# A change to a kernel

A Trainium2 kernel in raw Bass. Each change is traced through the code before it is run; then its result is given, and at the end why.

## The inputs

The reference program's inputs, by name, type and shape:

~~~text
x: float32 [8, 512, 512]
ctx_768: float32 [8, 512, 384]
L0_xattn_Wv: float32 [256, 512]
L0_xattn_bv: float32 [256]
L0_xattn_Wt: float32 [256, 384]
L0_xattn_bt: float32 [256]
L0_ffn_w1: float32 [2048, 512]
L0_ffn_conv_w: float32 [2048, 1, 3]
L0_ffn_conv_b: float32 [2048]
L0_ffn_w2: float32 [512, 2048]
L1_xattn_w_q: float32 [512, 512]
L1_xattn_b_q: float32 [512]
L1_xattn_w_k: float32 [384, 512]
L1_xattn_b_k: float32 [512]
L1_xattn_w_v: float32 [384, 512]
L1_xattn_b_v: float32 [512]
L1_xattn_w_o: float32 [512, 512]
L1_xattn_b_o: float32 [512]
L1_ffn_W_r: float32 [512, 512]
L1_ffn_W_k: float32 [512, 512]
L1_ffn_W_v: float32 [512, 512]
L1_ffn_mu_r: float32 [512]
L1_ffn_mu_k: float32 [512]
~~~

## The kernel

This version passes the check below. Parts that the changes do not touch are left out, as marked.

~~~python
from contextlib import ExitStack
import numpy as np
import concourse.bass as bass
from concourse import mybir
F32 = mybir.dt.float32
F16 = mybir.dt.float16
BF16 = mybir.dt.bfloat16
ALU = mybir.AluOpType
ACT = mybir.ActivationFunctionType
AX = mybir.AxisListType
P = 128
B, S, D = 8, 512, 512
DC, H0, F = 384, 256, 2048
NH, DH = 16, 32
TT = S // P
KD, KC, KH, KF = D // P, DC // P, H0 // P, F // P
NG = 4
# ... lines 18 to 20 left out
WS = 64.0
MROW = 3 * DH
MS = 64.0
class Tally:
    def __init__(self, sem, per, by=1, credited=None):
        self.sem, self.per, self.by = sem, per, by
        if credited is not None:
            credited.append(self)
    def count(self, b, k):
        return b * (self.per * self.by) + k * self.by + 1
    def wait(self, eng, b, k):
        n = self.count(b, k)
        if isinstance(n, int) and n <= 1:
            return
        eng.wait_ge(self.sem, n)
        if not isinstance(n, int) and eng.engine in (mybir.EngineType.Pool, mybir.EngineType.DVE, mybir.EngineType.SP):
            eng.nop(nofuse=True)
def program(nc, x_d, ctx_d, wv_d, bv_d, wt_d, bt_d, w1_d, cw_d, cb_d, w2_d,
            wq_d, bq_d, wk_d, bk_d, wvv_d, bvv_d, wo_d, bo_d, wr_d, wkk_d, wvo_d, mur_d, muk_d, out_d):
    with ExitStack() as ctx:
        X = ctx.enter_context(nc.sbuf_tensor("X", [P, B * TT * D], F32))
        ident = ctx.enter_context(nc.sbuf_tensor("ident", [P, P], F32))
        ones = ctx.enter_context(nc.sbuf_tensor("ones", [P, P], F32))
        mhalf = ctx.enter_context(nc.sbuf_tensor("mhalf", [P, TT], F32))
        banks = [ctx.enter_context(nc.psum_tensor(f"bank{i}", [P, 512], F32)) for i in range(8)]
        def tile(b, q):
            return X[:, bass.ds(b * (TT * D) + q * D, D)]
        wsum = ctx.enter_context(nc.sbuf_tensor("wsum", [P, 2 * B], F32))
        env = dict(nc=nc, wsum=wsum, X=X, ident=ident, ones=ones, mhalf=mhalf, banks=banks, tile=tile)
# ... lines 50 to 61 stand in the diff
            cosine_attention(env, x_d, ctx_d, wv_d, bv_d, wt_d, bt_d, raw, w1_d, w2_d)
            ternary_ffn(env, raw, w1_d, cw_d, cb_d, w2_d, ctx_d, wq_d, wk_d)
        softmax_attention(env, ctx_d, bq_d, bk_d, wvv_d, bvv_d, wo_d, bo_d, wr_d, wkk_d, mur_d, muk_d)
        channel_mix(env, wvo_d, out_d)
def credit(nc, tallies, done=()):
    with nc.Block() as block:
        @block.sync
        def _(e):
            for t in tallies:
                e.sem_inc(t.sem, 1 + (t.per * t.by if t in done else 0))
def norm_tools(env, a, sem, tally, load=None, parts=False):
    nc, X, tile = env["nc"], env["X"], env["tile"]
# ... lines 74 to 84 left out
    def normalise(e, b, tiles=range(TT)):
# ... lines 86 to 88 left out
        for q in tiles:
            e.tensor_scalar(z[:, q, :], tile(b, q), mv[:, q, 0:1], rstd[:, q:q + 1],
                            ALU.subtract, ALU.mult).then_inc(s_z.sem, 1)
# ... lines 92 to 96 left out
    def pool(e, b):
# ... lines 98 to 101 left out
        e.tensor_tensor(rstd[:, :], ve[:, :], env["mhalf"][:, :], ALU.pow).then_inc(s_rstd.sem, 1)
    def chunk(e, b, c, bank, src=None):
        for q in range(TT):
            last = e.transpose(bank[:, q * P:(q + 1) * P], (src or z)[:, q, c * P:(c + 1) * P], env["ident"][:, :])
# ... lines 106 to 114 left out
def load_split(items, s_raw, s_hi, s_lo):
    def sync(e, which=range(len(items))):
        for n in which:
            src, stage, hi, lo = items[n]
            e.dma_start(stage.rearrange("p (c n) -> p c n", n=src.shape[2]), src).then_inc(s_raw[n], 16)
    def scalar(e, which=range(len(items))):
        for n in which:
            src, stage, hi, lo = items[n]
            e.wait_ge(s_raw[n], 16)
            e.activation(hi, stage, ACT.Copy, scale=WS).then_inc(s_hi, 1)
    def vector(e, which=range(len(items))):
        for n in which:
            src, stage, hi, lo = items[n]
            e.wait_ge(s_hi, n + 1)
            e.scalar_tensor_tensor(lo, stage, WS, hi, ALU.mult, ALU.subtract).then_inc(s_lo, 1)
# ... lines 130 to 133 left out
def cosine_attention(env, x_d, ctx_d, wv_d, bv_d, wt_d, bt_d, raw, w1_d, w2_d):
    nc, X, tile, banks, ident, ones = (env[k] for k in ("nc", "X", "tile", "banks", "ident", "ones"))
    with ExitStack() as ctx:
        sb = lambda n, shape, dt=F32: ctx.enter_context(nc.sbuf_tensor("a_" + n, shape, dt))
        sem = lambda n: ctx.enter_context(nc.semaphore("a_" + n))
        a = dict(st=sb("st", [P, TT, 6]), mv=sb("mv", [P, TT, 2]), ve=sb("ve", [P, TT]), rstd=sb("rstd", [P, TT]),
                 z=env["z"])
        zh, zl, cf, ch, cl = (env[k] for k in ("zh", "zl", "cf", "ch", "cl"))
# ... lines 142 to 148 stand in the diff
        w, y = sb("w", [P, 2, S]), sb("y", [P, 2, S])
        z, mv, rstd = a["z"], a["mv"], a["rstd"]
        T, PB, NT, NV, DB = banks[0:2] + banks[6:8], banks[2:4], banks[4], banks[5], banks[6:8] + banks[2:4]
        credited = []
        tally = lambda n, per, by=1: Tally(sem(n), per, by, credited)
        s_x, s_cf = tally("x", 1, 16), tally("cf", 1, 16)
        s_hi, s_lo, s_bias, s_const, s_ws = (sem(n) for n in ("hi", "lo", "bias", "const", "ws"))
        s_raw, s_next = [sem(f"raw{i}") for i in range(2)], [sem(f"next{i}") for i in range(2)]
        s_zh, s_zl = tally("zh", KD), tally("zl", KD)
        s_ch, s_cl = tally("ch", 1), tally("cl", 1)
        s_proj, s_pf, s_sq = tally("proj", 2 * KH), tally("pf", 2 * KH), tally("sq", 2 * KH)
        s_ph, s_pl = tally("ph", 2 * KH), tally("pl", 2 * KH)
        s_norm, s_root, s_rec = tally("norm", 2), tally("root", 2), tally("rec", 2)
        s_nmr = tally("nmr", 2)
# ... lines 163 to 169 stand in the diff
            s_raw, s_hi, s_lo)
        def steps(e, step):
            step(0, False)
            batches(e, 1, B - 1, lambda b: step(b, False))
            step(B - 1, True)
        credit(nc, credited)
        block = ctx.enter_context(nc.Block())
        @block.sync
        def _(e):
            e.dma_start(X[:, 0:TT * D].rearrange("p (q d) -> p q d", d=D),
                        x_d[0:S, :].rearrange("(q p) d -> p q d", p=P)).then_inc(s_x.sem, 16)
            e.dma_start(cf[:, :, :], ctx_d[0:DC, :].rearrange("(c p) s -> p c s", p=P)).then_inc(s_cf.sem, 16)
            ws(e)
            e.dma_start(bias[:, 0:KH], bv_d).then_inc(s_bias, 16)
            e.dma_start(bias[:, KH:2 * KH], bt_d).then_inc(s_bias, 16)
            def body(b):
# ... lines 186 to 188 left out
                s_cl.wait(e, b, 0)
                e.dma_start(cf[:, :, :], ctx_d[bass.ds(b * DC, DC), :].rearrange("(c p) s -> p c s", p=P))\
                    .then_inc(s_cf.sem, 16)
            batches(e, 1, B, body)
        @block.gpsimd
        def _(e):
            e.memset(ident[:, :], 0.0).then_inc(s_const, 1)
            e.memset(ones[:, :], 1.0).then_inc(s_const, 1)
            e.memset(env["mhalf"][:, :], -0.5).then_inc(s_const, 1)
# ... lines 198 to 200 left out
            def context(b):
                s_ch.wait(e, b, 1)
                e.tensor_tensor(cl[:, :, :], cf[:, :, :], ch[:, :, :], ALU.subtract).then_inc(s_cl.sem, 1)
            def split(b, i):
# ... lines 205 to 208 left out
                e.tensor_tensor(pl[:, m, :], pf[:, m, :], ph[:, m, :], ALU.subtract).then_inc(s_pl.sem, 1)
# ... lines 210 to 213 left out
            def centre(b):
                s_rstd.wait(e, b, 1)
                e.tensor_tensor(nmr[:, :], mv[:, :, 0], rstd[:, :], ALU.mult).then_inc(s_nmr.sem, 1)
                s_nmr.wait(e, b, 1)
                e.tensor_scalar(nmr[:, :], nmr[:, :], -1.0, None, ALU.mult).then_inc(s_nmr.sem, 1)
            ln_p(e, 0)
            centre(0)
            context(0)
# ... lines 222 to 234 left out
        def _(e):
            def high(b, c):
                s_proj.wait(e, b, 0)
                s_T.wait(e, b, c + 1)
                e.activation(zh[:, c, :], T[c][:, :], ACT.Copy).then_inc(s_zh.sem, 1)
            def project(b, i):
# ... lines 241 to 251 left out
                e.activation(ph[:, m, :], pf[:, m, :], ACT.Copy).then_inc(s_ph.sem, 1)
# ... lines 253 to 257 left out
            def context(b):
                s_cf.wait(e, b, 1)
                s_proj.wait(e, b, KH - 2 * KH)
                e.activation(ch[:, :, :], cf[:, :, :], ACT.Copy).then_inc(s_ch.sem, 1)
# ... lines 262 to 294 left out
        def _(e):
            def low(b, c):
                s_zh.wait(e, b, c + 1)
                e.tensor_tensor(zl[:, c, :], T[c][:, :], zh[:, c, :], ALU.subtract).then_inc(s_zl.sem, 1)
# ... lines 299 to 315 left out
            def weigh(b, q):
# ... lines 317 to 319 left out
                e.tensor_tensor(y[:, q % 2, :], DB[q][:, :], w[:, q % 2, :], ALU.mult).then_inc(s_y.sem, 1)
# ... lines 321 to 346 left out
        def _(e):
            e.wait_ge(s_const, 4)
            def project(b, i):
                m = order[i]
                v = m < KH
                if i == 0:
                    s_cl.wait(e, b, 1)
                if i == KH:
                    s_zl.wait(e, b, KD)
# ... lines 356 to 359 left out
                k, wh, wl, ih, il = (KD, wvh, wvl, zh, zl) if v else (KC, wth, wtl, ch, cl)
# ... lines 361 to 366 left out
            def norms_t(b):
                s_w.wait(e, b, 0)
                s_sq.wait(e, b, KH)
                for m in range(KH):
                    last = e.matmul(NT[:, :], ones[:, :], sq[:, KH + m, :], start=(m == 0), stop=(m == KH - 1))
                last.then_inc(s_norm.sem, 1)
            def norms_v(b, tiles):
                if tiles[0] == 0:
                    s_sq.wait(e, b, 2 * KH)
                for q in tiles:
                    for m in range(KH):
                        last = e.matmul(NV[:, q:q + 1], sq[:, m, q * P:(q + 1) * P], ones[:, 0:1],
                                        start=(m == 0), stop=(m == KH - 1))
                if tiles[-1] == TT - 1:
                    last.then_inc(s_norm.sem, 1)
            def dots(b, q):
                s_pl.wait(e, b, 2 * KH)
                s_y.wait(e, b, 0)
                for m in range(KH):
                    rows = slice(q * P, (q + 1) * P)
                    e.matmul(DB[q][:, :], ph[:, m, rows], ph[:, KH + m, :], start=(m == 0), stop=False)
                    e.matmul(DB[q][:, :], ph[:, m, rows], pl[:, KH + m, :], start=False, stop=False)
                    last = e.matmul(DB[q][:, :], pl[:, m, rows], ph[:, KH + m, :], start=False, stop=(m == KH - 1))
                last.then_inc(s_dot.sem, 1)
            def transposed(b, c, prev=None):
                if c == 0:
                    s_z.wait(e, b, TT)
                if prev is not None and c < 2:
                    s_zl.wait(e, prev, c + 1)
# ... lines 396 to 400 left out
            e.wait_ge(s_lo, 2)
            def step(b, last):
                for i in range(2 * KH):
# ... lines 404 to 414 left out
def ternary_ffn(env, raw, w1_d, cw_d, cb_d, w2_d, ctx_d, wq_d, wk_d):
    nc, X, banks, ident, ones = (env[k] for k in ("nc", "X", "banks", "ident", "ones"))
    tile = lambda b, q: env["tile"](0 if isinstance(b, int) and b == B else b, q)
    with ExitStack() as ctx:
        sb = lambda n, shape, dt=F32: ctx.enter_context(nc.sbuf_tensor("f_" + n, shape, dt))
        sem = lambda n: ctx.enter_context(nc.semaphore("f_" + n))
        credited = []
        tally = lambda n, per, by=1: Tally(sem(n), per, by, credited)
# ... lines 423 to 442 stand in the diff
        am2, q2, s2, rs2 = sb("am2", [P, TT]), sb("q2", [P, TT]), sb("s2", [P, TT]), sb("rs2", [P, 2, TT])
        slot32 = lambda x, k: env[x][:, 2 * k * S:2 * (k + 1) * S].bitcast(F32)
        part, top, s2b = slot32("cx", 2), slot32("cx", 6), slot32("cx", 7)
        NY, NTP = 4, 3
        ORDER = tuple(range(NG, KF)) + tuple(range(NG))
# ... lines 448 to 450 left out
        GROUPS = ((0, NG), (NG, 14), (14, KF))
# ... lines 452 to 454 left out
        y = [slot32("wkv", 4), slot32("wkv", 5), slot32("cx", 0), slot32("cx", 1)]
        t = env["cx"][:, 2 * KC * S:4 * KC * S].bitcast(F32).rearrange("p (n s) -> p n s", s=S)
        wsum, wm, wr = sb("wsum", [P, 2]), sb("wm", [P, 2]), sb("wr", [P, 2])
        nround, round_c, shift = sb("nround", [P, 1]), sb("round", [P, 1]), sb("shift", [P, 1])
        ident16, nshift, w2sum = sb("ident16", [P, P], F16), sb("nshift", [P, P], F16), sb("w2sum", [P, D], F16)
        HB, AB, OB = banks[0:3], banks[3], banks[4:8]
        NHB = len(HB)
        s_wd, s_ws, s_wp, s_wm, s_wt, s_wq, s_c = (sem(n) for n in ("wd", "ws", "wp", "wm", "wt", "wq", "c"))
        s_zh, s_zl = tally("zh", KD), tally("zl", KD)
        s_am, s_r1, s_r2 = tally("am", 3), tally("r1", TT), tally("r2", TT)
        s_h, s_y, s_c1, s_g = (tally(n, KF) for n in ("h", "y", "c1", "g"))
        s_t, s_c3, s_pk = tally("t", KF), tally("c3", KF), tally("pk", 2 * len(GROUPS) - 1)
        s_aT, s_am2, s_rs2, s_bc, s_s2b = (tally(n, k) for n, k in
                                                 (("aT", 1), ("am2", 3), ("rs2", 1), ("bc", 1), ("s2b", 1)))
        s_u, s_gq = tally("u", KF), tally("gq", KF - len(BY_ACT))
        s_nmr, s_ga = tally("nmr", 2), tally("ga", len(BY_ACT))
        s_l2, s_res = tally("l2", KF + TT - 1), tally("res", TT)
        s_tm = sem("tm")
        stats, moments, normalise, ln_p, chunk, ln_t, s_T, s_z, s_rstd = norm_tools(dict(env, tile=tile), a, sem, tally, parts=True)
# ... lines 474 to 480 left out
        in_step = lambda when, j: [r for r in range(KF) if when(r) == j]
# ... lines 482 to 488 left out
        def slot(e, b, r):
            if r < NQ:
                s_l2.wait(e, b - 1, r + NQ + 1 if r + NQ + 1 < KF else s_l2.per)
# ... lines 492 to 504 left out
        def _(e):
# ... lines 506 to 508 left out
            s_h.wait(e, B - 1, KF)
            for r, d in ((raw_q, wq_d), (raw_k, wk_d)):
                e.dma_start(r.rearrange("p (c n) -> p c n", n=D), d.rearrange("(c p) n -> p c n", p=P)).then_inc(s_wd, 16)
            e.wait_ge(s_wd, 64)
            s_g.wait(e, B - 1, KF)
            s_pk.wait(e, B - 1, s_pk.per)
            e.dma_start(cf, ctx_d[0:DC, :].rearrange("(c p) s -> p c s", p=P)).then_inc(s_wd, 16)
        @block.gpsimd
        def _(e):
            e.memset(nround[:, :], -ROUND).then_inc(s_c, 1)
            e.memset(round_c[:, :], ROUND).then_inc(s_c, 1)
            e.memset(shift[:, :], RAISE).then_inc(s_c, 1)
            e.memset(nshift[:, :], -SHIFT).then_inc(s_c, 1)
            def scaled(b, odd, r):
# ... lines 523 to 525 left out
                e.tensor_tensor(o, o, s2b[:, :], ALU.mult).then_inc(s_u.sem, 1)
# ... lines 527 to 531 left out
            def centre(b):
                s_rstd.wait(e, b, 1)
                e.tensor_tensor(nmr[:, :], mv[:, :, 0], rstd[:, :], ALU.mult).then_inc(s_nmr.sem, 1)
                s_nmr.wait(e, b, 1)
                e.tensor_scalar(nmr[:, :], nmr[:, :], -1.0, None, ALU.mult).then_inc(s_nmr.sem, 1)
            def step(b, odd, has_a, has_c, ahead, ahead2, extra=False):
                for j in range(KF):
                    if has_c:
                        for r in in_step(lambda r: SCALED[r] - KF, j):
# ... lines 541 to 551 left out
            centre(1)
            steps(e, step)
            for r in (12, 13, 14, 15):
                scaled(B - 2, 0, r)
            s_s2b.wait(e, B - 1, 1)
# ... lines 557 to 567 stand in the diff
                s_h.wait(e, b - 1, 0)
                s_T.wait(e, b, c + 1)
                e.activation(zh(odd, c), bank[:, :], ACT.Copy).then_inc(s_zh.sem, 1)
            def middle(b, odd, j):
                s_g.wait(e, b, j - NY + 1)
                s_h.wait(e, b, j + 1)
                e.activation(y[j % NY], hb(odd, j), ACT.Identity, bias=cb[:, j:j + 1],
                             scale=cwm[:, 3 * j + 1:3 * j + 2]).then_inc(s_y.sem, 1)
            def late(b, odd, j):
                s_c3.wait(e, b, j + 1 - NTP if odd or j >= NTP else min(j - 1, 0))
                e.activation(t[:, (j + odd) % NTP, 0:S - 1], hb(odd, j)[:, 1:S], ACT.Copy,
                             scale=cwm[:, 3 * j + 2:3 * j + 3]).then_inc(s_t.sem, 1)
# ... lines 580 to 591 left out
            def rescaled(b, q):
                s_am.wait(e, b, 3)
                e.activation(z[:, q, :], z[:, q, :], ACT.Identity, scale=s1[:, q:q + 1], bias=round_c[:, 0:1])\
                    .then_inc(s_r1.sem, 1)
            def normalised(b, q):
                s_nmr.wait(e, b, 2)
                s_T.wait(e, b, 0)
                e.activation(z[:, q, :], tile(b, q), ACT.Identity, bias=nmr[:, q:q + 1], scale=rstd[:, q:q + 1])\
                    .then_inc(s_z.sem, 1)
            def spread_out(b):
                s_u.wait(e, b, 0)
                s_bc.wait(e, b, 1)
                e.activation(s2b[:, :], AB[:, :], ACT.Copy).then_inc(s_s2b.sem, 1)
            def settled(n, i):
                e.wait_ge(s_wt, 2 * (KD * n + i + 1))
                r, q = ((w1raw, w1q), (w2raw, w2q))[n]
                last = e.activation(q[:, i * F:(i + 1) * F], r[:, i * F:(i + 1) * F], ACT.Identity, bias=nround[:, 0:1])
                if i == KD - 1:
                    last.then_inc(s_wq, 1)
            def step(b, odd, has_a, has_c, ahead, ahead2, extra=False):
                for j in range(KF):
                    mine = []
                    if has_c:
                        mine += [(b - 2, odd, r) for r in in_step(lambda r: act_step(r) - KF, j) if on_act(r)]
# ... lines 616 to 623 left out
                    elif has_a:
                        silu(b - 1, 1 - odd, KF - 2 + j, has_c)
# ... lines 626 to 631 left out
                    if has_a and not has_c and j == 1:
                        e.wait_ge(s_ws, 2)
                        e.activation(w2sum[:, :], AB[:, :], ACT.Copy).then_inc(s_wq, 1)
# ... lines 635 to 643 left out
            e.wait_ge(s_c, 4)
            e.activation(ident16[:, :], ident[:, :], ACT.Copy).then_inc(s_c, 1)
# ... lines 646 to 658 left out
            e.wait_ge(s_wq, 1)
            steps(e, step)
            silu(B - 1, 1, KF - 2, True)
            silu(B - 1, 1, KF - 1, True)
            for r in (10, 11, 12, 14):
                whole(B - 2, 0, r)
            spread_out(B - 1)
            e.wait_ge(s_wd, 64)
            s_T.wait(e, B, KD)
# ... lines 668 to 679 stand in the diff
                slot(e, B - 1, r)
                e.activation(gq[:, r % NQ, :], o, ACT.Identity, bias=shift[:, 0:1]).then_inc(s_ga.sem, 1)
        @block.vector
        def _(e):
            def weight_scales():
                e.tensor_reduce(wsum[:, :], env["wsum"][:, :].rearrange("p (b i) -> p i b", i=2), AX.X, ALU.add)\
                    .then_inc(s_ws, 1)
                e.wait_ge(s_wp, 1)
                e.tensor_scalar(wm[:, :], HB[0][:, 0:2], 1.0 / (F * D), 1e-5, ALU.mult, ALU.max).then_inc(s_wm, 1)
# ... lines 689 to 692 left out
                e.tensor_scalar(cwm[:, :], cw[:, :], wm[:, 0:1], None, ALU.mult).then_inc(s_wm, 2)
            def ratio(n, i):
                piece = raw[n][:, i * F:(i + 1) * F]
                e.tensor_scalar(piece, piece, wr[:, n:n + 1], 1.0, ALU.mult, ALU.min).then_inc(s_wt, 1)
            def ternary(n, i):
                piece = raw[n][:, i * F:(i + 1) * F]
# ... lines 699 to 703 left out
            def token_scales(b):
# ... lines 705 to 707 left out
                e.tensor_scalar(rs1[:, :], am[:, :], 1e-5, 1.0 / 127.0, ALU.max, ALU.mult).then_inc(s_am.sem, 1)
                s_am.wait(e, b, 2)
                e.reciprocal(s1[:, :], rs1[:, :]).then_inc(s_am.sem, 1)
            def rescale(b, q):
                s_r1.wait(e, b, q + 1)
                e.tensor_scalar(z[:, q, :], z[:, q, :], ROUND, rs1[:, q:q + 1], ALU.subtract, ALU.mult)\
                    .then_inc(s_r2.sem, 1)
            def low(b, odd, c, bank):
                s_zh.wait(e, b, c + 1)
                e.tensor_tensor(zl(odd, c), bank[:, :], zh(odd, c), ALU.subtract).then_inc(s_zl.sem, 1)
# ... lines 718 to 721 left out
            def taps(b, odd, j):
# ... lines 723 to 725 left out
                e.scalar_tensor_tensor(o[:, 1:S], h[:, 0:S - 1], cwm[:, 3 * j:3 * j + 1], o[:, 1:S],
                                       ALU.mult, ALU.add).then_inc(s_c1.sem, 1)
# ... lines 728 to 741 left out
            def scales(b):
# ... lines 743 to 746 left out
                e.tensor_scalar(q2[:, :], am2[:, :], 1e-5, 1.0 / 127.0, ALU.max, ALU.mult).then_inc(s_am2.sem, 1)
# ... lines 748 to 750 left out
            def residual(b, odd, q):
                s_rs2.wait(e, b, 1)
                s_l2.wait(e, b, KF + q)
                e.scalar_tensor_tensor(tile(b, q), OB[q][:, :], rs2[:, odd, q:q + 1], tile(b, q),
                                       ALU.mult, ALU.add).then_inc(s_res.sem, 1)
# ... lines 756 to 816 left out
            e.wait_ge(s_wq, 1)
# ... lines 818 to 827 left out
            for n, r in enumerate(mine):
                o = g(1, ORDER[r])
                e.tensor_tensor(o, o, s2b[:, :], ALU.mult).then_inc(s_tm, 1)
# ... lines 831 to 842 left out
        def _(e):
            def linear1(b, odd, j):
                if j == 0:
                    s_zl.wait(e, b, KD)
# ... lines 847 to 872 left out
            def linear2(b, r, split=False):
                if r == 0:
                    s_res.wait(e, b, 0)
                    if split:
                        s_zl.wait(e, b + 2, KD)
# ... lines 878 to 887 left out
            def step(b, odd, has_a, has_c, ahead, ahead2, extra=False):
                for j in range(KF):
# ... lines 890 to 896 left out
                    if not has_a and j == 15:
                        e.wait_ge(s_wq, 2)
                        s_zl.wait(e, b + 1, 1)
# ... lines 900 to 903 left out
                    if has_a and j == 4:
                        if not has_c:
                            e.wait_ge(s_wq, 3)
# ... lines 907 to 915 left out
            for c in range(KD):
                s_zl.wait(e, 0, max(c - 1, 0))
                chunk(e, 0, c, first_bank(c))
            e.wait_ge(s_wq, 1)
# ... lines 920 to 923 left out
            for r in range(13, KF):
# ... lines 925 to 928 left out
            for r in range(KF):
# ... lines 930 to 934 left out
def softmax_attention(env, ctx_d, bq_d, bk_d, wv_d, bv_d, wo_d, bo_d, wr_d, wkk_d, mur_d, muk_d):
    nc, X, tile, banks, ident, ones = (env[k] for k in ("nc", "X", "tile", "banks", "ident", "ones"))
# ... lines 937 to 953 left out
    with ExitStack() as ctx:
        sb = lambda n, shape, dt=F32: ctx.enter_context(nc.sbuf_tensor("s_" + n, shape, dt))
        sem = lambda n: ctx.enter_context(nc.semaphore("s_" + n))
        credited = []
        tally = lambda n, per, by=1: Tally(sem(n), per, by, credited)
# ... lines 959 to 961 left out
        zz, cx, wq, wkv, mu, omu = (env[k] for k in ("zz", "cx", "wq", "wkv", "mu", "omu"))
        rows_of, zh, zl, cf, ch, cl = (env[k] for k in ("rows_of", "zh", "zl", "cf", "ch", "cl"))
        qkh, qkl = rows_of(cx, 4 * KC, 4 * KC + 2), rows_of(cx, 4 * KC + 2, 4 * KC + 4)
        part_w = lambda x, k, i: x[:, i * k * D:(i + 1) * k * D]
        wh = dict(q=part_w(wq, KD, 0), k=part_w(wkv, KC, 0), v=part_w(wkv, KC, 2), o=sb("woh", [P, KD * D], F16)[:, :])
# ... lines 967 to 973 stand in the diff
        AT = sb("AT", [P, 2, S])
        ath, atl = sb("ath", [P, NG, S], F16), sb("atl", [P, NG, S], F16)
        zf = zz[:, :].bitcast(F32).rearrange("p (c s) -> p c s", s=S + 1)
        xh, xl = rows_of(cx, 0, 2 * KD), rows_of(cx, 2 * KD, 4 * KD)
        flat = lambda x: x.rearrange("p m h s -> p (m h s)").bitcast(F32)
        raw_k, raw_r = flat(QA[:, 0:2, :, :]), flat(QA[:, 2:4, :, :])
        part = [flat(KA[:, 0:1, :, :])[:, k * S:(k + 1) * S] for k in range(2)]
        xf = [flat(KA[:, 1:2, :, :])[:, k * S:(k + 1) * S] for k in range(2)] + [qkf[:, :]]
        mixed_h = [(wq[:, 0:KD * D], wq[:, KD * D:]), (wkv[:, 0:KD * D], wkv[:, KD * D:2 * KD * D])]
        SC, MX, NUM, DEN, R6, R7 = banks[0:2], banks[2:4], banks[4], banks[5], banks[6], banks[7]
        s_hi, s_lo, s_b, s_c = (sem(n) for n in ("hi", "lo", "b", "c"))
        s_raw = [sem(f"raw{i}") for i in range(4)]
        s_cf = tally("cf", 1, 16)
        s_zh, s_zl, s_ch, s_cl = tally("zh", KD), tally("zl", KD), tally("ch", KC), tally("cl", 1)
        s_p, s_qkf, s_qkh, s_qkl = (tally(n, 2 * NG) for n in ("p", "qkf", "qkh", "qkl"))
# ... lines 989 to 998 left out
        begun = len(credited)
        s_part, s_xf, s_xh, s_xl = (tally(n, 2 * KD) for n in ("part", "xf", "xh", "xl"))
        norm_env = dict(env, tile=lambda b, q: tile(0 if isinstance(b, int) and b == B else b, q))
        stats, moments, normalise, ln_p, chunk, ln_t, s_T, s_z, s_rstd = norm_tools(norm_env, a, sem, tally, parts=True)
        es = E[:, :, :].rearrange("p u s -> p (u s)")
        ws, wa, wvec = load_split([(d.rearrange("(c p) n -> p c n", p=P), st[:, o:o + k * D], wh[n][:, :], wl[n][:, :])
                                   for n, k, d, st, o in (("v", KC, wv_d, es, 0), ("o", KD, wo_d, es, KD * D))],
                                  s_raw, s_hi, s_lo)
# ... lines 1007 to 1023 left out
        def stack(e, b, m, w):
            if w == 0:
                s_sc.wait(e, b, 16 * (m + 1) - 16 * NG)
            s_qkh.wait(e, b, 2 * m + w + 1)
            s_qkl.wait(e, b, 2 * m + w + 1)
            dst = (QA, KA)[w]
            parts = ((qkh, qkh, qkl), (qkh, qkl, qkh))[w]
            for i in range(3):
# ... lines 1032 to 1038 stand in the diff
            def context(b):
                s_cl.wait(e, b, 0)
                e.dma_start(cf[:, :, :], (ctx_d[bass.ds(b * DC, DC), :]).rearrange("(c p) s -> p c s", p=P))\
                    .then_inc(s_cf.sem, 16)
            def step(b, m, first, last):
                proj = what(b, m, first, last)[0]
                if m == 0 and not last:
                    context(b + 1)
# ... lines 1047 to 1049 left out
                if last and m == 2:
                    e.wait_ge(s_sc.sem, s_sc.count(b, 16 * 2))
                    e.wait_ge(s_raw[2], 32)
                    e.dma_start(raw_k.rearrange("p (c n) -> p c n", n=D), wkk_d.rearrange("(c p) n -> p c n", p=P))\
# ... lines 1054 to 1063 left out
            e.dma_start(mu[:, 0:KD], muk_d).then_inc(s_raw[2], 16)
            e.dma_start(mu[:, KD:2 * KD], mur_d).then_inc(s_raw[2], 16)
# ... lines 1066 to 1070 left out
        def _(e):
            def context(b):
                s_ch.wait(e, b, KC)
                e.tensor_tensor(cl[:, :, :], cf[:, :, :], ch[:, :, :], ALU.subtract).then_inc(s_cl.sem, 1)
            def low(b, m, w):
                s_sh[(m - 1) % NG][w].wait(e, b, NSH if m else 0)
                s_qkh.wait(e, b, 2 * m + w + 1)
                e.tensor_tensor(qkl[:, w, :], qkf[:, :], qkh[:, w, :], ALU.subtract).then_inc(s_qkl.sem, 1)
# ... lines 1079 to 1083 left out
            def divided(b, m):
                s_o.wait(e, b, 0)
                s_ah.wait(e, b, m + 1)
                e.tensor_tensor(atl[:, m, :], AT[:, m % 2, :], ath[:, m, :], ALU.subtract).then_inc(s_al.sem, 1)
            def mixed(i):
# ... lines 1089 to 1092 left out
                e.tensor_tensor(xl[:, i, :], xf[i % 3], xh[:, i, :], ALU.subtract).then_inc(s_xl.sem, 1)
            def step(b, m, first, last):
                proj, nxt, div = what(b, m, first, last)
                if proj:
                    if m == 2:
                        context(b + 1)
                    low(*proj, 0)
                    low(*proj, 1)
                if last and m == 1:
                    s_p.wait(e, b, 2 * NG - 1)
                    e.memset(zf[:, :, 0:1], 0.0).then_inc(s_c, 1)
                    e.wait_ge(s_raw[2], 32)
                    e.tensor_scalar(omu[:, :], mu[:, :], -1.0, 1.0, ALU.mult, ALU.add).then_inc(s_c, 1)
# ... lines 1106 to 1111 left out
                    divided(b, 0)
                e.tensor_tensor(tile(b, m), tile(b, m), bo[:, :], ALU.add).then_inc(s_bo.sem, 1)
                if m == 0:
                    ln_p(e, b + 1)
                summed(b, m, 1, 0)
# ... lines 1117 to 1126 stand in the diff
            for q in range(TT):
                e.wait_ge(s_ah.sem, s_ah.count(B - 1, NG) + q)
                cols = slice(q * P, (q + 1) * P)
                e.tensor_tensor(atl[:, NG - 1, cols], AT[:, 1, cols], ath[:, NG - 1, cols], ALU.subtract)\
                    .then_inc(s_al.sem, 1)
# ... lines 1132 to 1134 left out
        def _(e):
            def high(b, c, bank):
                s_p.wait(e, b, -1)
                s_T.wait(e, b, c + 1)
                e.activation(zh[:, c, :], bank[:, :], ACT.Copy).then_inc(s_zh.sem, 1)
            def context(b, c):
                s_cf.wait(e, b, 1)
                s_vp.wait(e, b, 0)
                e.activation(ch[:, c, :], cf[:, c, :], ACT.Copy).then_inc(s_ch.sem, 1)
            def queries(b, m, w):
                s_qkl.wait(e, b, 2 * m + w)
                s_p.wait(e, b, 2 * m + w + 1)
                e.activation(qkf[:, :], (R6, R7)[w][:, :], ACT.Identity, bias=(bq, bk)[w][:, m:m + 1],
                             scale=1 / WS).then_inc(s_qkf.sem, 1)
                s_sh[(m - 1) % NG][w].wait(e, b, NSH if m else 0)
                s_qkf.wait(e, b, 2 * m + w + 1)
                e.activation(qkh[:, w, :], qkf[:, :], ACT.Copy).then_inc(s_qkh.sem, 1)
            def values(b, m, bank=None):
                s_pv.wait(e, b, 16 * (m + 1) - 16 * NG)
                s_vp.wait(e, b, m + 1)
                e.activation(V[:, m, :, :], (bank or (R6, R7)[m == 3])[:, :].rearrange("p (t d) -> p t d", t=TT), ACT.Copy, scale=1 / WS)\
                    .then_inc(s_V.sem, 1)
            def exponential(b, m, u):
# ... lines 1158 to 1169 left out
                e.activation(E[:, SLOT[k] + h, :], SC[u % 2][:, :], ACT.Exp, scale=1.0 / float(np.sqrt(DH)))\
                    .then_inc(s_ex.sem, 1)
            def numerators(b, m):
                s_al.wait(e, b, m - 1)
                e.wait_ge(s_pv.sem, s_pv.count(b, 16 * (m + 1)))
                e.activation(AT[:, m % 2, :], NUM[:, :], ACT.Copy).then_inc(s_av.sem, 1)
            def divided(b, m):
# ... lines 1177 to 1180 left out
                e.activation(ath[:, m, :], AT[:, m % 2, :], ACT.Copy).then_inc(s_ah.sem, 1)
            def rows(b, m):
                s_mT.wait(e, b, m + 1)
                s_md[(m - 1) % NG].wait(e, b, 1 if m else 0)
                e.activation(mrow[:, :], MX[0][0:4, :], ACT.Copy, scale=-1.0 / MS).then_inc(s_mrow.sem, 1)
                e.wait_ge(s_mrow.sem, s_mrow.count(b, m + 1))
                s_sc.wait(e, b, 16 * (m + 1) - 16 * NG)
                e.dma_start(QA[MROW:MROW + 1, m, :, :], mrow[0:4, :]).then_inc(s_md[m].sem, 16)
            def shifted(c):
                s_p.wait(e, B - 1, 2 * NG - 1)
                s_T.wait(e, B, c + 1)
                e.activation(zf[:, c, 1:S + 1], R7[:, :], ACT.Copy).then_inc(s_zh.sem, 1)
            def mix(i):
                if i < 2 * KD:
                    c = i % KD
                    if i == 0:
                        e.wait_ge(s_sc.sem, s_sc.count(B - 1, 16 * 2))
                        e.wait_ge(s_c, 3)
                        s_vp.wait(e, B - 1, NG)
                    s_zh.wait(e, B, c + 1)
                    s_xf.wait(e, 0, max(i - 1, 0))
                    e.activation(part[i % 2], zf[:, c, 0:S], ACT.Copy, scale=omu[:, i:i + 1]).then_inc(s_part.sem, 1)
                if i:
                    s_xf.wait(e, 0, i)
                    e.activation(xh[:, i - 1, :], xf[(i - 1) % 3], ACT.Copy).then_inc(s_xh.sem, 1)
            def step(b, m, first, last):
                proj, nxt, div = what(b, m, first, last)
                if m == 2 and not last:
                    for c in range(KC):
                        context(b + 1, c)
# ... lines 1211 to 1240 left out
            for m in range(2):
                values(0, m, SC[m])
            queries(0, 1, 0)
            queries(0, 1, 1)
# ... lines 1245 to 1251 stand in the diff
            for q in range(TT):
                cols = slice(q * P, (q + 1) * P)
                e.wait_ge(s_an.sem, s_an.count(B - 1, NG) + q)
                e.activation(AT[:, 1, cols], AT[:, 1, cols], ACT.Identity, bias=bv[:, NG - 1:NG]).then_inc(s_ab.sem, 1)
                e.wait_ge(s_ab.sem, s_ab.count(B - 1, NG) + q)
                e.activation(ath[:, NG - 1, cols], AT[:, 1, cols], ACT.Copy).then_inc(s_ah.sem, 1)
# ... lines 1258 to 1262 left out
            e.activation(mixed_h[1][0], raw_r, ACT.Copy, scale=WS).then_inc(s_hi, 1)
        @block.vector
        def _(e):
            def low(b, c, bank):
                s_zh.wait(e, b, c + 1)
                e.tensor_tensor(zl[:, c, :], bank[:, :], zh[:, c, :], ALU.subtract)\
                    .then_inc(s_zl.sem, 1)
# ... lines 1270 to 1277 left out
            def divide(b, m):
                s_av.wait(e, b, m + 1)
                s_rc.wait(e, b, 4 * (m + 1))
                e.tensor_tensor(AT[:, m % 2, :], AT[:, m % 2, :], DEN[:, :], ALU.mult).then_inc(s_an.sem, 1)
            def residual(b, q, bank=R6):
                s_bo.wait(e, b, q + 1)
                s_o.wait(e, b, q + 1)
                e.scalar_tensor_tensor(tile(b, q), bank[:, :], 1 / WS, tile(b, q), ALU.mult, ALU.add)\
                    .then_inc(s_res.sem, 1)
            def mix(i):
                s_part.wait(e, 0, i + 1)
                s_xl.wait(e, 0, max(i - 2, 0))
                if i == 2:
                    s_qkl.wait(e, B - 1, 2 * NG)
                e.scalar_tensor_tensor(xf[i % 3], zf[:, i % KD, 1:S + 1], mu[:, i:i + 1], part[i % 2],
                                       ALU.mult, ALU.add).then_inc(s_xf.sem, 1)
            def step(b, m, first, last):
# ... lines 1295 to 1302 left out
                for u in range(UNITS):
                    if m == 1 and not first and u in RESIDUAL:
                        residual(b - 1, RESIDUAL[u])
                    if m == 1 and not last and u - 1 in T_UNITS:
                        low(b + 1, T_UNITS.index(u - 1), R7)
                    if last and m == 3:
                        if u == 1:
# ... lines 1310 to 1316 stand in the diff
                            mix(XF_UNITS.index(u))
                    if nxt and u + MAX_AHEAD < UNITS:
                        maximum(*nxt, u + MAX_AHEAD)
                    if div:
                        for i in RC_UNITS[m].get(u, ()):
                            reciprocals(*div, i)
                    if div and u == AN_UNIT:
                        divide(*div)
                    if m == 0:
                        if u in STATS_UNITS:
                            stats(e, b + 1, STATS_UNITS.index(u))
                        if u == STATS_UNITS[-1]:
# ... lines 1329 to 1335 stand in the diff
            wvec(e, (1,))
            steps(step, e)
            s_av.wait(e, B - 1, NG)
            for i in range(TT):
                cols = slice(i * P, (i + 1) * P)
                reciprocals(B - 1, NG - 1, i)
                e.wait_ge(s_rc.sem, s_rc.count(B - 1, 4 * (NG - 1) + i + 1))
                e.tensor_tensor(AT[:, 1, cols], AT[:, 1, cols], DEN[:, cols], ALU.mult).then_inc(s_an.sem, 1)
            mix(KD)
            for q in range(TT):
# ... lines 1346 to 1348 left out
                if q == TT - 1:
                    e.wait_ge(s_hi, 3)
                    s_p.wait(e, B - 1, 2 * NG)
                    e.scalar_tensor_tensor(mixed_h[1][1], raw_r, WS, mixed_h[1][0], ALU.mult, ALU.subtract)\
                        .then_inc(s_lo, 1)
        @block.tensor
        def _(e):
# ... lines 1356 to 1363 left out
            def queries(b, m, w, c):
                n, k, xh, xl = (("q", KD, zh, zl), ("k", KC, ch, cl))[w]
                if c == 0:
                    if m == 0:
                        (s_zl, s_cl)[w].wait(e, b, (KD, 1)[w])
# ... lines 1369 to 1372 left out
                last = product((R6, R7)[w][:, :], cols(wh), cols(wl), lambda c: xh[:, c, :], lambda c: xl[:, c, :], c, k)
                if c == k - 1:
                    last.then_inc(s_p.sem, 1)
            def values(b, m, t, i=None):
# ... lines 1377 to 1383 left out
                for c in range(KC):
                    last = product(banks[i][:, t * P:(t + 1) * P], rows(ch), rows(cl), cols(wh), cols(wl), c, KC)
# ... lines 1386 to 1422 left out
            def transposed(b, c, end=False):
# ... lines 1424 to 1427 left out
                reader[7] = (s_zh if end else s_zl, b, c + 1)
            def output(b, q, c, i=6, end=False):
# ... lines 1430 to 1438 left out
                last = product(banks[i][:, :], rows(ath), rows(atl), cols(wh), cols(wl), c, NG)
                if c == NG - 1:
                    last.then_inc(s_o.sem, 1)
            def step(b, m, first, last):
# ... lines 1443 to 1462 left out
                for u in range(UNITS):
# ... lines 1464 to 1475 left out
                    if proj and u in V_UNITS[m]:
                        values(*proj, V_UNITS[m].index(u))
                    if div and u == DN_LATE:
                        denominators(*div, 1)
                    if u in PV_UNIT:
# ... lines 1481 to 1489 stand in the diff
            for k in range(UNITS):
# ... lines 1491 to 1497 stand in the diff
            denominators(B - 1, NG - 1, 1)
            for q in range(TT):
                for c in range(NG):
                    output(B - 1, q, c, 6 + q % 2, True)
def channel_mix(env, wvo_d, out_d):
    nc, X, tile, banks, ident = (env[k] for k in ("nc", "X", "tile", "banks", "ident"))
    with ExitStack() as ctx:
        sb = lambda n, shape, dt=F32: ctx.enter_context(nc.sbuf_tensor("m_" + n, shape, dt))
        sem = lambda n: ctx.enter_context(nc.semaphore("m_" + n))
        credited = []
        tally = lambda n, per, by=1: Tally(sem(n), per, by, credited)
        a = dict(st=sb("st", [P, TT, 6]), mv=sb("mv", [P, TT, 2]), ve=sb("ve", [P, TT]), rstd=sb("rstd", [P, TT]),
                 z=sb("z", [P, TT, D]))
        zz, cx, wq, wkv, mu, omu = (env[k] for k in ("zz", "cx", "wq", "wkv", "mu", "omu"))
        stage = sb("stage", [P, KD * D])
        zf = zz[:, :].bitcast(F32).rearrange("p (c s) -> p c s", s=S + 1)
# ... lines 1514 to 1516 left out
        kh, kl = sb("kh", [P, KD, S], F16), sb("kl", [P, KD, S], F16)
        r, y = sb("r", [P, TT, D]), sb("y", [P, 2, D])
        wh = [wq[:, 0:KD * D], wkv[:, 0:KD * D], sb("wvh", [P, KD * D], F16)[:, :]]
        wl = [wq[:, KD * D:], wkv[:, KD * D:2 * KD * D], sb("wvl", [P, KD * D], F16)[:, :]]
        T, KB, RB, VB = banks[0:2], banks[2:4], banks[4:6], banks[6:8]
        s_hi, s_lo = sem("hi"), sem("lo")
# ... lines 1523 to 1528 left out
        others = len(credited)
        ln_v, ln_p, ln_t, s_T, s_z = norm_tools(env, a, sem, tally)
        ws, wa, wvec = load_split([(wvo_d.rearrange("(c p) n -> p c n", p=P), stage[:, :], wh[2], wl[2])], s_raw, s_hi, s_lo)
        credit(nc, credited, [s_zf, s_part, s_xf, s_xh, s_xl, *credited[others:]])
# ... lines 1533 to 1546 left out
        def _(e):
            def mixed(b):
                for i in range(2 * KD):
                    s_xh.wait(e, b, i + 1)
                    e.tensor_tensor(xl[:, i, :], xf[:, i % 3, :], xh[:, i, :], ALU.subtract).then_inc(s_xl.sem, 1)
            def squared(b):
                s_vp.wait(e, b, 0)
                for m in range(KD):
                    s_kh.wait(e, b, m + 1)
                    e.tensor_tensor(kl[:, m, :], kk[:, m % 3, :], kh[:, m, :], ALU.subtract).then_inc(s_kl.sem, 1)
# ... lines 1557 to 1566 left out
        def _(e):
            def transposed(b):
                s_xf.wait(e, b, 0)
                for c in range(KD):
                    s_T.wait(e, b, c + 1)
                    e.activation(zf[:, c, 1:S + 1], T[c % 2][:, :], ACT.Copy).then_inc(s_zf.sem, 1)
            def mix(b, i):
# ... lines 1574 to 1579 left out
                if i:
# ... lines 1581 to 1585 left out
                    e.activation(xh[:, i - 1, :], xf[:, (i - 1) % 3, :], ACT.Copy).then_inc(s_xh.sem, 1)
            def keys(b):
                s_vp.wait(e, b, 0)
                for m in range(KD):
                    s_kk.wait(e, b, max(m - 1, 0))
                    s_kp.wait(e, b, m + 1)
                    e.activation(kf[:, m % 2, :], KB[m % 2][:, :], ACT.Relu, scale=1 / WS).then_inc(s_kf.sem, 1)
# ... lines 1593 to 1596 left out
                    e.activation(kh[:, m, :], kk[:, m % 3, :], ACT.Copy).then_inc(s_kh.sem, 1)
            def gate(b, q):
                s_y.wait(e, b, 0)
                s_rp.wait(e, b, q + 1)
                e.activation(r[:, q, :], RB[q % 2][:, :], ACT.Sigmoid, scale=1 / WS).then_inc(s_r.sem, 1)
# ... lines 1602 to 1618 left out
        def _(e):
            def mix(b, i):
# ... lines 1621 to 1623 left out
                e.scalar_tensor_tensor(xf[:, i % 3, :], zf[:, c, 1:S + 1], mu[:, i:i + 1], part[:, i % 2, :],
                                       ALU.mult, ALU.add).then_inc(s_xf.sem, 1)
# ... lines 1626 to 1650 left out
        def _(e):
# ... lines 1652 to 1665 left out
            def gates(b):
                for q in range(TT):
# ... lines 1668 to 1671 left out
                    product(RB[q % 2][:, :], rows(xh), rows(xl), lambda c: wh[1][:, c * D:(c + 1) * D],
                            lambda c: wl[1][:, c * D:(c + 1) * D], KD).then_inc(s_rp.sem, 1)
            def values(b):
                for q in range(TT):
# ... lines 1676 to 1679 left out
                    product(VB[q % 2][:, :], rows(kh), rows(kl), lambda c: wh[2][:, c * D:(c + 1) * D],
                            lambda c: wl[2][:, c * D:(c + 1) * D], KD).then_inc(s_vp.sem, 1)
            def step(b, last, first=False):
# ... lines 1683 to 1686 left out
                if first:
                    e.wait_ge(s_lo, 1)
# ... lines 1689 to 1726 left out
~~~

## The check

Each version is built for the chip and then run in the instruction-level simulator with its race detector on. The run must end, and the outputs must be finite and agree with the reference within bounds. A version can fail by a data race, a semaphore race, a deadlock, NaN or inf, wrong values, a read of memory that it has not written, or a refusal by the build. The simulator fills memory that was never written with NaN and refuses most reads of bytes that still belong to an earlier tile.

## Change 1, to the kernel above

~~~diff
--- before.py
+++ after.py
@@ -50,12 +50,14 @@
         sm = lambda n, shape, dt=F32: ctx.enter_context(nc.sbuf_tensor("sm_" + n, shape, dt))
         env.update(zz=sm("zz", [P, 2 * KD * (S + 1)], F16), cx=sm("cx", [P, 4 * KD * S], F16),
                    wq=sm("wq", [P, 2 * KD * D], F16), wkv=sm("wkv", [P, 4 * KC * D], F16),
-                   mu=sm("mu", [P, 2 * KD]), omu=sm("omu", [P, 2 * KD]))
+                   mu=sm("mu", [P, 2 * KD]), omu=sm("omu", [P, 2 * KD]), big=sm("big", [P, KD * F], F16))
         rows_of = lambda x, lo, hi: x[:, lo * S:hi * S].rearrange("p (c s) -> p c s", s=S)
         zz, cx = env["zz"], env["cx"]
         env.update(rows_of=rows_of, zh=rows_of(zz, 0, KD), zl=rows_of(zz, KD, 2 * KD),
                    cf=cx[:, 0:2 * KC * S].bitcast(F32).rearrange("p (c s) -> p c s", s=S),
                    ch=rows_of(cx, 2 * KC, 3 * KC), cl=rows_of(cx, 3 * KC, 4 * KC),
+                   raw_q=env["big"][:, 0:2 * KD * D].bitcast(F32),
+                   raw_k=env["big"][:, 2 * KD * D:2 * (KD + KC) * D].bitcast(F32),
                    z=env["wkv"][:, 0:2 * TT * D].bitcast(F32).rearrange("p (q d) -> p q d", d=D))
         with ExitStack() as ffn:
             raw = [ffn.enter_context(nc.sbuf_tensor(n, [P, KD * F], F32)) for n in ("w1raw", "w2raw")]
@@ -142,7 +144,8 @@
         wvh, wvl = sb("wvh", [P, KD * H0], F16), sb("wvl", [P, KD * H0], F16)
         wth, wtl = sb("wth", [P, KC * H0], F16), sb("wtl", [P, KC * H0], F16)
         bias = sb("bias", [P, 2 * KH])
-        pf, sq = sb("pf", [P, 2 * KH, S]), sb("sq", [P, 2 * KH, S])
+        pf, sq = (env["big"][:, k * 4 * KH * S:(k + 1) * 4 * KH * S].bitcast(F32).rearrange("p (m s) -> p m s", s=S)
+                  for k in range(2))
         ph, pl = (env["rows_of"](env["wq"], k * 2 * KH, (k + 1) * 2 * KH) for k in range(2))
         nt, nmr = sb("nt", [P, S]), sb("nmr", [P, TT])
         nv, rv = sb("nv", [P, TT]), sb("rv", [P, TT])
@@ -163,7 +166,7 @@
         s_dot, s_w, s_y, s_add = tally("dot", TT), tally("w", TT), tally("y", TT), tally("add", TT)
         order = [*range(KH, 2 * KH), *range(KH)]
         stats, moments, normalise, ln_p, chunk, ln_t, s_T, s_z, s_rstd = norm_tools(env, a, sem, tally, s_x, parts=True)
-        stage = pf[:, :, :].rearrange("p m s -> p (m s)")
+        stage = env["big"][:, 0:4 * KH * S].bitcast(F32)
         ws, wa, wvec = load_split([
             (wv_d.rearrange("(c p) n -> p c n", p=P), stage[:, 0:KD * H0], wvh[:, :], wvl[:, :]),
             (wt_d.rearrange("(c p) n -> p c n", p=P), stage[:, KD * H0:(KD + KC) * H0], wth[:, :], wtl[:, :])],
@@ -423,20 +426,18 @@
         a = dict(st=sb("st", [P, TT, 6]), mv=sb("mv", [P, TT, 2]), ve=sb("ve", [P, TT]), rstd=sb("rstd", [P, TT]),
                  z=env["z"])
         z, mv, rstd = a["z"], a["mv"], a["rstd"]
-        w1q, w2q = sb("w1q", [P, KD * F], F16), sb("w2q", [P, KF * D], F16)
+        w1q, w2q = env["big"], sb("w2q", [P, KF * D], F16)
         w1raw, w2raw = raw
         NG, NQ = 8, 8
         pairs = w1raw[:, :].rearrange("p (j s i) -> p j s i", s=S, i=2)
         gq = w2raw[:, 0:NQ * S].rearrange("p (j s) -> p j s", s=S)
         whole16 = w2raw[:, 0:NQ * S].bitcast(F16).rearrange("p (j s t) -> p j s t", s=S, t=2)
         others = w2raw[:, NQ * S:].rearrange("p (j s i) -> p j s i", s=S, i=2)
-        zz, wq, wkv, cf, ch, cl = (env[k] for k in ("zz", "wq", "wkv", "cf", "ch", "cl"))
+        zz, wq, wkv, cf, ch = (env[k] for k in ("zz", "wq", "wkv", "cf", "ch"))
         zh = lambda odd, c: (zz, wq)[odd][:, c * S:(c + 1) * S]
         zl = lambda odd, c: (zz, wq)[odd][:, (KD + c) * S:(KD + c + 1) * S]
-        raw_q = w1q[:, 0:2 * KD * D].bitcast(F32)
-        raw_k = w1q[:, 2 * KD * D:2 * (KD + KC) * D].bitcast(F32)
+        raw_q, raw_k = env["raw_q"], env["raw_k"]
         next_h = (wq[:, 0:KD * D], wkv[:, 0:KC * D])
-        next_l = (wq[:, KD * D:2 * KD * D], wkv[:, KC * D:2 * KC * D])
         cw, cwm, cb = sb("cw", [P, 3 * KF]), sb("cwm", [P, 3 * KF]), sb("cb", [P, KF])
         nmr = sb("nmr", [P, TT])
         am, s1, rs1 = sb("am", [P, TT]), sb("s1", [P, TT]), sb("rs1", [P, TT])
@@ -557,11 +558,6 @@
             for r in TAIL_SHARED:
                 o = g(1, ORDER[r])
                 e.tensor_tensor(o, o, s2b[:, :], ALU.mult).then_inc(s_u.sem, 1)
-            for n, r in enumerate((raw_q, raw_k)):
-                e.wait_ge(s_wq, 5 + 2 * n)
-                e.tensor_tensor(next_l[n], r, next_h[n], ALU.subtract).then_inc(s_c, 1)
-            e.wait_ge(s_wq, 8)
-            e.tensor_tensor(cl, cf, ch, ALU.subtract).then_inc(s_c, 1)
         @block.scalar
         def _(e):
             def high(b, odd, c, bank):
@@ -668,12 +664,9 @@
             s_c3.wait(e, B - 1, KF)
             for n, r in enumerate(TAIL_SHARED):
                 o = g(1, ORDER[r])
-                if n in (0, 2):
-                    e.activation((raw_q, raw_k)[n // 2], (raw_q, raw_k)[n // 2], ACT.Copy, scale=WS).then_inc(s_wq, 1)
-                if n in (1, 3):
-                    e.wait_ge(s_wq, 3 + n)
-                    e.activation(next_h[n // 2], (raw_q, raw_k)[n // 2], ACT.Copy).then_inc(s_wq, 1)
-                if n == 4:
+                if n in (1, 2):
+                    e.activation(next_h[n - 1], (raw_q, raw_k)[n - 1], ACT.Copy, scale=WS).then_inc(s_wq, 1)
+                if n == 3:
                     e.wait_ge(s_wd, 80)
                     e.activation(ch, cf, ACT.Copy).then_inc(s_wq, 1)
                 e.wait_ge(s_u.sem, s_u.count(B - 1, n + 1))
@@ -967,7 +960,8 @@
         wl = dict(q=part_w(wq, KD, 1), k=part_w(wkv, KC, 1), v=part_w(wkv, KC, 3), o=sb("wol", [P, KD * D], F16)[:, :])
         bq, bk, bv, bo = sb("bq", [P, NG]), sb("bk", [P, NG]), sb("bv", [P, NG]), sb("bo", [P, D])
         qkf = sb("qkf", [P, S])
-        QA, KA = sb("QA", [P, NG, 4, S], F16), sb("KA", [P, NG, 4, S], F16)
+        QA = sb("QA", [P, NG, 4, S], F16)
+        KA = env["big"][:, :].rearrange("p (m h s) -> p m h s", m=NG, h=4)
         V = sb("V", [P, NG, TT, 4 * DH])
         mx, mrow = sb("mx", [P, TT, 4]), sb("mrow", [4, S], F16)
         E = sb("E", [P, 12, S])
@@ -1032,7 +1026,7 @@
                 for h in range(4):
                     e.dma_start(dst[i * DH:(i + 1) * DH, m, h, :], parts[i][h * DH:(h + 1) * DH, w, :])\
                         .then_inc(s_sh[m][w].sem, 16)
-        credit(nc, credited, [s_zh, s_zl, s_cf, s_ch, s_cl, *credited[begun + 4:]])
+        credit(nc, credited, [s_zh, s_zl, s_cf, s_ch, *credited[begun + 4:]])
         block = ctx.enter_context(nc.Block())
         @block.sync
         def _(e):
@@ -1117,10 +1111,16 @@
                 summed(b, m, 1, 1)
                 if div and m != 1:
                     divided(*div)
+            context(0)
             e.wait_ge(s_b, 64)
-            for m in range(2):
-                low(0, m, 0)
-                low(0, m, 1)
+            low(0, 0, 0)
+            low(0, 0, 1)
+            e.wait_ge(s_lo, 2)
+            s_qkl.wait(e, 0, 2)
+            e.memset(KA[MROW:MROW + 1, :, :, :], MS).then_inc(s_c, 1)
+            e.wait_ge(s_c, 1)
+            low(0, 1, 0)
+            low(0, 1, 1)
             steps(step, e)
             mixed(2)
             mixed(3)
@@ -1245,7 +1245,7 @@
             wa(e, (1,))
             e.wait_ge(s_c, 1)
             rows(0, 0)
-            e.wait_ge(s_lo, 2)
+            e.wait_ge(s_lo, 4)
             steps(step, e, unrolled=True)
             numerators(B - 1, NG - 1)
             s_o.wait(e, B - 1, 0)
@@ -1310,7 +1310,7 @@
                             e.wait_ge(s_raw[2], 48)
                             s_p.wait(e, b, 2 * NG - 1)
                             e.tensor_scalar(mixed_h[0][0], raw_k, WS, None, ALU.mult).then_inc(s_lo, 1)
-                            e.wait_ge(s_lo, 3)
+                            e.wait_ge(s_lo, 5)
                             e.scalar_tensor_tensor(mixed_h[0][1], raw_k, WS, mixed_h[0][0], ALU.mult, ALU.subtract)\
                                 .then_inc(s_lo, 1)
                         if u in XF_UNITS:
@@ -1329,7 +1329,8 @@
                             moments(e, b + 1)
                     if m == 1 and u < TT:
                         normalise(e, b + 1, (u,))
-            e.memset(KA[MROW:MROW + 1, :, :, :], MS).then_inc(s_c, 1)
+            for x, n in ((env["raw_q"], "q"), (env["raw_k"], "k")):
+                e.scalar_tensor_tensor(wl[n], x, WS, wh[n], ALU.mult, ALU.subtract).then_inc(s_lo, 1)
             wvec(e, (0,))
             for k in range(UNITS):
                 maximum(0, 0, k)
@@ -1481,9 +1482,11 @@
                         attend(b, m, PV_UNIT.index(u))
             for m in range(2):
                 for w, k in ((0, KD), (1, KC)):
+                    if m == 0:
+                        e.wait_ge(s_lo, w + 1)
                     for c in range(k):
                         queries(0, m, w, c)
-            e.wait_ge(s_lo, 1)
+            e.wait_ge(s_lo, 3)
             for m in range(2):
                 for t in range(TT):
                     values(0, m, t, m)
@@ -1491,7 +1494,7 @@
                 maximum(0, 0, k)
             rows(0, 0)
             s_V.wait(e, 0, 2)
-            e.wait_ge(s_lo, 2)
+            e.wait_ge(s_lo, 4)
             steps(step, e)
             attend(B - 1, NG - 1, TT - 1)
             denominators(B - 1, NG - 1, 0)
~~~

### Trace

1. Hunks in order.
 - Program: new outer tensor `big` [128, 8192] F16 (16 KiB), with `raw_q` and `raw_k` as views of it.
 - Attention: `pf` and `sq` become F32 views of `big`, and `stage` a view of its first half.
 - FFN names: `w1q` becomes `big`; `cl` and `next_l` go.
 - FFN gpsimd tail: the two `next_l` subtractions and the `cl` subtraction go, with waits on `s_wq` 5, 7, 8.
 - FFN scalar tail: the raw weights are no longer scaled in place; `next_h` is written at n = 1, 2 and `ch` at n = 3.
 - Softmax names: `KA` becomes a view of `big`.
 - Credit: `s_cl` leaves the done list.
 - Softmax gpsimd: `context(0)`, a wait on `s_lo` 2, the `KA` row memset on `s_c`, and unrolled `low` calls.
 - Scalar, vector and tensor: `s_lo` thresholds rise by 2; vector gains two residual-weight instructions; tensor gains two waits.

2. Shapes. `pf`: `k * 4 * KH * S` gives 4096 F16 per view, so 2048 F32 = 4 x 512; two views fill 8192 exactly. `stage` has 2048 F32, and the loads use 1024 + 768 = 1792. `raw_q` is F16 0:4096, that is 2048 F32 = KD*D. `raw_k` is 4096:7168, that is 1536 F32 = KC*D. `KA` is 4*4*512 = 8192. `w1q` needs KD*F = 8192. All fit.

3. Space. Is any phase larger? Attention loses 8 + 8 KiB, FFN loses 16, softmax loses 16; each gains 16, so the first three phases are level. Only `channel_mix` grows by 16 KiB. It no longer holds `w1raw`/`w2raw` (64 KiB). Its visible sum is X 64, `zz` 8, `cx` 16, `wq` 8, `wkv` 12, `big` 16, plus `z`, `stage`, `kh`/`kl`, `r` at 8 each, `y` 4, `wvh`/`wvl` 8 and small rings: roughly 190 KiB at most, against about 208 usable. Not close to the limit.

4. FFN scalar tail. What precedes `next_h`? `e.wait_ge(s_wd, 64)` covers the raw loads, `s_T.wait(e, B, KD)` the transposes that read `z`, and `s_c3.wait(e, B - 1, KF)` the last taps. `next_h[0]` is wq 0:2048, the odd `zh`; `s_c3` at batch 7 follows all of linear1's outputs. `next_h[1]` is wkv 0:1536, inside `z` (0:4096), now one trip earlier, at n = 2; the `s_T` wait already stands before the loop. The `y` slots in `wkv` start at 4096, so they are disjoint.

5. `ch` at n = 3 waits `s_wd` 80. Can the DMA behind it depend on this loop? Sync issues it after `s_g` and `s_pk` of batch B-1. Those belong to the last silu and the peaks; scalar has run `silu(B - 1, 1, KF - 1, True)` and `spread_out(B - 1)` beforehand. The producers of `s_pk` are not printed, but nothing printed ties them to the shared scaling of n = 3. `ch` lies on cx 3072:4608, over `t`, whose readers `s_c3` has drained.

6. The removed gpsimd block: who still needs `next_l` and `cl`? `next_l[0]` was wq 2048:4096 and `next_l[1]` wkv 1536:3072. Those are exactly `wl["q"]` and `wl["k"]`, which vector now writes as `raw * WS - wh`. Raw is unscaled now, so WS is applied once on each side: h = fp16(64 raw), l = 64 raw - h. The loop reads `env["raw_k"]`, not the local `raw_k` on `QA`. The operands are F32 and F16 in SBUF with an F16 output, the same form as `load_split`'s vector function.

7. `cl` counts. `s_cl` has per 1 and now starts at credit 1. `context(0)` waits `s_ch.wait(e, 0, KC)`: count 0 + 3 + 1 = 4, and `s_ch` is credited 1 + 3 = 4, so it runs at once and takes `s_cl` to 2. Tensor's first K query waits `s_cl` count(0,1) = 2. Sync's reload of `cf` for batch 1 waits count(1,0) = 2, so it cannot overwrite `cf` before `cl(0)` is done. Scalar's rewrite of `ch` for batch 1 waits `s_cf` (1,1), hence that DMA, hence `cl(0)`. The last context is b = 7, reaching 9 = 1 + 8. No off-by-one.

8. `s_lo` sequence on vector: q → 1, k → 2, `wvec(e, (0,))` → 3, `wvec(e, (1,))` → 4, later `mixed_h[0][0]` → 5 with its own wait at 5, then 6, and `mixed_h[1][1]` in the tail → 7. Tensor waits 1 before `queries(0,0,0)`, 2 before `queries(0,1-st operand k)`, 3 before values, 4 before steps. Scalar waits 4. All increments come from one engine in order, so no threshold is met by another. Vector's q and k instructions wait for nothing, so tensor's new waits cannot close a cycle. That correction of naming: the second is `queries(0, 0, 1, c)`.

9. Does a write to `KA` hit raw data still being read? `raw_q` lies under `KA[:, 0:2]`. The first K stack DMA, m = 0 w = 1, writes `KA[0:96, 0]`. It waits `s_qkl` (0,2); gpsimd's `low(0,0,1)` waits `s_qkh` (0,2); scalar's query waits `s_p` (0,2); that increment is on the matmul tensor issues after `e.wait_ge(s_lo, 2)`. Both vector reads are complete by then. Later stacks come later on the same chain.

10. The row memset, `KA[MROW:MROW + 1, ...]`, is one partition at 96, on gpsimd in SBUF. It also overwrites raw bytes. Its neighbour `e.wait_ge(s_lo, 2)` orders it after both vector reads. The stacks write partitions 0:96, disjoint from it. Who reads row 96? The score matmuls, after `rows`: scalar waits `s_c` 1 before `rows(0, 0)`, whose DMA signals `s_md`. Every later `s_qkl` also follows the memset through gpsimd's `e.wait_ge(s_c, 1)`.

11. Can gpsimd block there? `s_qkl.wait(e, 0, 2)` is count 3: credit 1 plus its two `low` calls just before. The memset then gives 1, and `low(0,1,0)` waits the m = 0 stack, which needs only those `s_qkl` counts. Scalar's `queries(0,1,0)` needs `s_qkl` count 3, also given before the memset. No cycle. Later `s_c` increments are the zf memset → 2 and `omu` → 3, matching `e.wait_ge(s_c, 3)`.

12. Phase changes of `big`: attention's `pf`/`sq`, FFN's `w1q` and softmax each sit in their own Block, and `raw_q` loads wait `s_h.wait(e, B - 1, KF)`, the end of linear1's reads of `w1q`. `part` and the first two buffers of `xf` at the softmax end still view `KA` with the same extents.

13. Weighing: no fault followed from the printed lines. The riskiest new access is the K stack DMA into `big` over `raw_q`, closed by tensor's `e.wait_ge(s_lo, w + 1)` through `s_p`, `s_qkh` and `s_qkl`. Residual doubt lies in the left-out waits and in the prologue order of scalar. The forecast is a pass.

Verdict before the run: it passes the check (chance of passing: 87 in 100).

### Result

The version passed the check.

## Why change 1 passed

A near version failed with a data race:

~~~text
RaceCondition: Serialization hazard (Pool instruction with Q7 core 6 writing SBUF partitions 96-111 then Pool instruction with Q7 core 0 writing SBUF partitions 96-111): the earlier instruction is Pool instruction #402 and engine Pool is only synchronized with Pool instructions through #401 when the current instruction issues; two Q7 cores both reading, or both writing, the same 16 SBUF partitions at the same time can corrupt data and hang the Pool engine (seen on trn2 hardware). Make the Pool engine wait for the earlier instruction's completion before it issues the current one.
Earlier instruction:
[cut]
~~~

From that version to this one:

~~~diff
--- before.py
+++ after.py
@@ -1117,5 +1117,7 @@
             low(0, 0, 1)
             e.wait_ge(s_lo, 2)
+            s_qkl.wait(e, 0, 2)
             e.memset(KA[MROW:MROW + 1, :, :, :], MS).then_inc(s_c, 1)
+            e.wait_ge(s_c, 1)
             low(0, 1, 0)
             low(0, 1, 1)
~~~

The easiest place to break is the new `e.memset(KA[MROW:MROW + 1, :, :, :], MS)` on gpsimd. `MROW` is 3 * 32 = 96, so the operand starts at partition 96, and the cores are counted from there: core 0 does the write. Just before it, `low(0, 0, 1)` writes `qkl[:, w, :]` over all 128 partitions, where core 6 owns 96-111. Different bytes, same 16 partitions.

The Trainium skill's GPSIMD page says consecutive Pool instructions are no barrier between Q7 cores. The rule that two cores may not both write one group of 16 partitions at once comes from the message.

`s_qkl.wait(e, 0, 2)` closes this: count 3, the credit plus both `low` calls, so `low(0, 0, 1)` has completed. `e.wait_ge(s_lo, 2)` counts only vector work. After the memset, `e.wait_ge(s_c, 1)` closes the mirror case, core 0 and then core 6 in `low(0, 1, 0)`. That call's `s_sh` wait follows the stack DMAs, which do not depend on the memset.

The near version lacks both waits. Its message, core 6 then core 0, with Pool synchronized only through #401, fits `low(0, 0, 1)` (likely #402) and then the memset. The mirror case alone was not run. Before the change the memset stood on vector, so this Pool pair did not exist.

On a chip. No chip run of this version is shown, and a pass in the simulator leaves that open.

The trace in hindsight. The forecast was right, but no step gave the reason that the near run exposes. Steps 10 and 11 quote all three waits and read them as order against vector's raw reads, order for later `s_qkl` counts, and freedom from a cycle. Neither asks which Q7 core serves partition 96. Step 13 ranks the K stack DMA as riskiest; its chain in step 9 recounts correctly and does close that access.

Step 3's "roughly 190 KiB" includes an estimate: the tensors it names add to about 168 KiB, the rest being left-out allocations. Step 5 leaves the producers of `s_pk` open. The pass settles the space and deadlock doubts for the build and the simulator only.

To carry over. When a change puts a Pool instruction whose operand starts at a nonzero partition between full-height Pool instructions, count its Q7 cores from that start and check for a completion wait both before and after it, even where the bytes are disjoint.
